# A change to a kernel

A Trainium2 kernel in raw Bass. Each change is traced through the code before it is run; then its result is given, and at the end why.

## The inputs

From the reference program:

~~~python
kernel_name = 'mk_perceiver_d2_seqx_r4_f9fba0'
~~~

The reference program's inputs, by name, type and shape:

~~~text
x: float32 [1, 256, 512]
ctx_2048: float32 [1, 4096, 512]
L0_xattn_Wq: float32 [512, 2048]
L0_xattn_Wk: float32 [512, 2048]
L0_xattn_Wv: float32 [512, 2048]
L0_xattn_Wo: float32 [2048, 512]
L0_attn_W_qkv: float32 [512, 1536]
L0_attn_W_out: float32 [512, 512]
L0_attn_b_out: float32 [512]
L0_ffn_W_up: float32 [512, 512]
L0_ffn_W_down: float32 [512, 512]
L0_ffn_W_gate: float32 [8, 512]
L0_ffn_W_expert: float32 [512, 512]
L1_xattn_W_qkv: float32 [1536, 512]
L1_xattn_W_o: float32 [512, 512]
L1_xattn_beta_q: float32 []
L1_xattn_beta_k: float32 []
L1_xattn_gate: float32 []
L1_xattn_log_tau: float32 []
L1_attn_W_qkv: float32 [512, 1536]
L1_attn_b_qkv: float32 [1536]
L1_attn_W_proj: float32 [512, 512]
L1_attn_b_proj: float32 [512]
L1_ffn_router_w: float32 [64, 512]
L1_ffn_w1: float32 [64, 192, 512]
L1_ffn_v1: float32 [64, 192, 512]
L1_ffn_w2: float32 [64, 192, 512]
~~~

## The kernel

This version passes the check below. Parts that the changes do not touch are left out, as marked.

~~~python
from contextlib import ExitStack
import numpy as np
import concourse.bass as bass
from concourse import mybir
F32 = mybir.dt.float32
F32R = mybir.dt.float32r
BF16 = mybir.dt.bfloat16
U32 = mybir.dt.uint32
ALU = mybir.AluOpType
ACT = mybir.ActivationFunctionType
AX = mybir.AxisListType
P = 128
T, D = 256, 512
TT, DT = T // P, D // P
# ... lines 15 to 32 left out
def matmuls(e, dst, terms):
    for n, (lhs, rhs) in enumerate(terms):
# ... lines 35 to 38 left out
class Steps:
    def __init__(self, sem):
        self.sem, self.count = sem, 0
    def done(self, instruction):
        self.count += 1
        instruction.then_inc(self.sem, 1)
    def wait(self, e):
        e.wait_ge(self.sem, self.count)
def build(nc, a, out):
    ctx = ExitStack()
    with ctx:
        def sems(names):
            return [ctx.enter_context(nc.semaphore(n)) for n in names.split()]
        def sb(name, shape, dt=F32, scope=ctx):
            return scope.enter_context(nc.sbuf_tensor(name, shape, dt))
        places = [0]
        def place(offset, *specs):
            places[0] += 1
            with ExitStack() as scope:
                if offset:
                    sb(f"gap{places[0]}", [P, offset // 4], F32, scope)
                return [sb(n, shape, dt, scope) for n, shape, dt in specs]
# ... lines 61 to 72 left out
        twin = ctx.enter_context(nc.psum_tensor("bank67", [P, 1024], F32))
        consts_set, = sems("consts_set")
        ln_var, ln_rstd, ln_xn, ln_turned, ln_xT, vector_step = sems("ln_var ln_rstd ln_xn ln_turned ln_xT vector_step")
        own = Steps(vector_step)
# ... lines 77 to 84 left out
        def norm_stats(e, n, i):
            own.done(e.bn_stats(stats[:, i, :], x[:, i, :]))
            own.wait(e)
            own.done(e.bn_aggr(meanvar[:, i, :], stats[:, i, :]))
            own.wait(e)
            e.tensor_scalar(vareps[:, i:i + 1], meanvar[:, i, 1:2], EPS, None, ALU.add).then_inc(ln_var, 1)
        def norm_apply(e, n, i, xn):
            e.wait_ge(ln_rstd, TT * n + i + 1)
            e.tensor_scalar(xn[:, i, :], x[:, i, :], meanvar[:, i, 0:1], rstd[:, i:i + 1], ALU.subtract, ALU.mult).then_inc(ln_xn, 1)
# ... lines 94 to 99 left out
        def stay_awake(e, bank, count):
            for _ in range(count):
                e.matmul(bank[:, 0:P], ident[:], ident[:], start=True, stop=True)
# ... lines 103 to 166 left out
        qo_value = {which: 16 * (n + 1) for n, which in enumerate(qo_order)}
        landing = {0: (0, 16), 1: (1, 16), 2: (2, 16), 3: (0, 32), 4: (2, 32), 5: (0, 48), 6: (2, 48), 7: (0, 64)}
        CTX_HALVES = (slice(0, DT // 2), slice(DT // 2, DT))
        def chunk(j):
            return slice(j * CH, (j + 1) * CH)
# ... lines 172 to 178 left out
        def of_chunk(j, m=None):
            return slice(j * CT, (j + 1) * CT) if m is None else slice(j * CT + m * CT // 2, j * CT + (m + 1) * CT // 2)
# ... lines 181 to 209 left out
        def half_place(i):
            g, k = divmod(i, 2 * DT)
            return g + 2, k // 2, slice(k % 2 * HALF, (k % 2 + 1) * HALF)
        def halves_done(i):
            return 1 + DT + i
        WV_HALVES = (slice(0, DT // 2), slice(DT // 2, DT))
# ... lines 216 to 324 left out
        def tensor_cross(e):
# ... lines 326 to 334 left out
            def project_k(h, j):
# ... lines 336 to 343 left out
                for c in range(DT):
# ... lines 345 to 347 left out
                    for m, (l, r) in enumerate(three):
                        t = e.matmul(banks[b][:], l, r, start=(c == 0 and m == 0), stop=(c == DT - 1 and m == 2))
                t.then_inc(k_projected, 1)
            def scores(h, j):
# ... lines 352 to 358 left out
                for i in range(CT):
                    kk = slice(i * P, (i + 1) * P)
                    t = matmuls(e, twin[:, i * T:(i + 1) * T], three_pass([((hi[:, kk], lo[:, kk]), (q_hi[:], q_lo[:]))]))
                t.then_inc(scored, 1)
            def project_v(u):
                g, kt = divmod(u, KVT)
                j, kk = kt // CT, slice(kt % CT * P, (kt % CT + 1) * P)
# ... lines 366 to 368 left out
                for c in range(DT):
# ... lines 370 to 374 left out
                    for m, (l, r) in enumerate(three):
# ... lines 376 to 409 left out
            def finish_head(h):
                e.wait_ge(o_moved, h + 1)
                if h < XH - 1:
                    columns_of_sums(h, slice(0, P))
# ... lines 414 to 420 left out
                if h == XH - 1:
                    columns_of_sums(h, slice(0, 1))
            e.wait_ge(consts_set, IDENT_SET)
            stay_awake(e, banks[0], 17)
# ... lines 425 to 469 left out
            stay_awake(e, banks[K_BANK], 6)
# ... lines 471 to 473 left out
        def scalar_cross(e):
# ... lines 475 to 490 left out
            def round_q(h):
# ... lines 492 to 494 left out
                e.activation(q_hi[:], banks[Q_BANK][:, 0:T], ACT.Copy, scale=Q_SCALE).then_inc(q_rounded, 1)
            def round_ctx(j):
                b, value = landing[j]
                for n, cs in enumerate(CTX_HALVES if j == 0 else (slice(0, DT),)):
# ... lines 499 to 634 left out
        def vector_cross(e):
# ... lines 636 to 648 left out
            def split_q(h):
                e.wait_ge(q_rounded, h + 1)
                e.scalar_tensor_tensor(q_lo[:], banks[Q_BANK][:, 0:T], Q_SCALE, q_hi[:].bitcast(F32),
                                       ALU.mult, ALU.subtract).then_inc(q_split, 1)
            def split_ctx(j):
                b, _ = landing[j]
                for n, cs in enumerate(CTX_HALVES if j == 0 else (slice(0, DT),)):
# ... lines 656 to 663 left out
            def keep_max(h, j):
# ... lines 665 to 671 left out
                else:
                    for two in (Sj[:, 0:2], Sj[:, 2:4]):
                        own.wait(e)
                        own.done(e.tensor_tensor(mx[:], mx[:], two, ALU.max))
                if j == NCH - 1:
                    own.wait(e)
# ... lines 678 to 681 left out
                    e.tensor_reduce(mxr[:], mx[:].rearrange("p a t -> p t a"), AX.X, ALU.max).then_inc(max_folded, 1)
            def keep_last_max():
                own.wait(e)
                e.wait_ge(max_ready, XH - 1)
                own.done(e.tensor_reduce(mxr[:], mx[:].rearrange("p a t -> p t a"), AX.X, ALU.max))
                own.wait(e)
                e.wait_ge(scored, NH)
                own.done(e.tensor_reduce(mx[:, 0, :], twin[:].rearrange("p (a t) -> p t a", t=T), AX.X, ALU.max))
                own.wait(e)
# ... lines 691 to 699 left out
            def sum_e(h, j):
# ... lines 701 to 707 left out
                else:
                    for m, two in enumerate((Sj[:, 0:2], Sj[:, 2:4])):
# ... lines 710 to 723 left out
            def move_o(h):
# ... lines 725 to 727 left out
                e.tensor_reduce(oT[:], banks[O_BANK][:].rearrange("p (a t) -> p t a", t=T), AX.X, ALU.add).then_inc(o_moved, 1)
            def fold_sum(h):
# ... lines 730 to 732 left out
                e.tensor_reduce(esum_t[:], esum[:].rearrange("p a t -> p t a"), AX.X, ALU.add).then_inc(sum_folded, 1)
# ... lines 734 to 738 left out
            def add_tile(h, i):
                e.wait_ge(y_projected, h + 1)
                e.wait_ge(sum_inverted, h + 1)
                e.scalar_tensor_tensor(x[:, i, :], banks[Y_BANKS[i]][:], small[:, i:i + 1], x[:, i, :],
                                       ALU.mult, ALU.add).then_inc(x_added, 1)
# ... lines 744 to 851 left out
            own.done(e.tensor_scalar(ones_r[:], ident[:], 0.0, 1.0, ALU.mult, ALU.add))
            own.wait(e)
# ... lines 854 to 932 left out
        def att_memory(tag):
            return place(
                WORK, (f"{tag}w_qkv", [P, 3, DT, D], F32), (f"{tag}w_out", [P, DT, D], F32), (f"{tag}b_out", [P, D], F32),
                (f"{tag}b_qk", [P, 8], F32), (f"{tag}b_v", [P, D], F32), (f"{tag}xn", [P, TT, D], F32),
                (f"{tag}qkT", [P, 8, T], F32), (f"{tag}v", [P, TT, D], F32), (f"{tag}q8", [P, 4, T], BF16), (f"{tag}k8", [P, 4, T], BF16),
                (f"{tag}v8", [P, TT, D], F32), (f"{tag}eT", [P, RING, TT * T], F32), (f"{tag}inv", [P, T], F32),
                (f"{tag}mx", [P, 2, TT, SHG], F32), (f"{tag}rest", [P, TT, SHG], F32), (f"{tag}sc", [P, 32], F32))
        att_mem = (att_memory("l0_"), att_memory("l1_"))
        w_gate, w_router = place(WORK + 82 * KB, ("w_gate", [P, DT, NE0], F32), ("w_router", [P, DT, E], F32))
        negs, negsT, ones_bf, ident_bf, ones_32 = place(
            WORK + 82 * KB + 4 * (DT * NE0 + DT * E), ("negs", [P, 2, TT, P], BF16), ("negsT", [P, 2, T], BF16),
            ("ones_bf", [P, P], BF16), ("ident_bf", [P, P], BF16), ("ones_32", [P, SHD], F32))
        att_w_in = sems("att_wq_in att_wk_in att_wv_in")
        att_wout_in, att_b_in = sems("att_wout_in att_b_in")
        ATT_B, ATT_W = (16, 64), (16, 48)
        qk_projected, qk_moved, av_projected, av_moved = sems("qk_projected qk_moved av_projected av_moved")
        mag_found, mag_max, quant_scaled, quant_mag, quant_val, quant_done = sems(
            "mag_found mag_max quant_scaled quant_mag quant_val quant_done")
        as_done, as_max, as_negs, as_turned, as_moved, as_doneT, as_raised, as_summed, as_weighed, ao_moved = sems(
            "as_done as_max as_negs as_turned as_moved as_doneT as_raised as_summed as_weighed ao_moved")
        att_out, att_added = sems("att_out att_added")
        W_BANK = twin[:, D:2 * D]
        def row_bank(r):
            return banks[r % 3][:]
        def turned_bank(r):
            return banks[3 + r][:] if r < 3 else twin[:, 0:D]
        def sum_bank(f):
            return W_BANK[:, T:2 * T] if f < 2 else banks[(0, 5)[f - 2]][:, 0:T]
        def value_bank(f):
            return W_BANK[:, 0:T] if f < 3 else banks[4][:, 0:T]
        def qk_bank(k, n):
            return banks[n][:] if k == 0 or n in (0, 2) else (banks[3][:], twin[:, 0:D])[n // 2]
        def v_bank(k, i):
            return banks[4 + i][:] if k == 0 or i == 0 else W_BANK
        OUT_OF = (banks[2], banks[1])
        QK_ORDER = ((1, 3, 5, 7), (1, 5, 3, 7))
        def head_rows(r):
            return slice(SHD * r, SHD * (r + 1))
        def project_qk(e, k, features, lo, hi):
            w = att_mem[k][0]
            for f in features:
                if f % 4 == 0:
                    e.wait_ge(att_w_in[f // 4], ATT_W[k])
                t = matmuls(e, qk_bank(k, f // 2)[:, f % 2 * T + lo:f % 2 * T + hi],
                            [(w[:, f // 4, c, f % 4 * P:(f % 4 + 1) * P], xT[:, c, lo:hi]) for c in range(DT)])
                if f % 2 and hi == T:
                    t.then_inc(qk_projected, 1)
        def project_values(e, k, i):
            w = att_mem[k][0]
            e.wait_ge(att_w_in[2], ATT_W[k])
            e.wait_ge(ln_xT, TT * (1 if k == 0 else 4) + i + 1)
            matmuls(e, v_bank(k, i), [(xT[:, c, i * P:(i + 1) * P], w[:, 2, c, :]) for c in range(DT)]).then_inc(av_projected, 1)
        def gpsimd_attention(e, k):
            e.memset(negs[:], 0.0).then_inc(consts_set, 1)
            if k == 0:
                e.memset(ones_bf[:], 1.0).then_inc(consts_set, 1)
                e.memset(ones_32[:], 1.0).then_inc(consts_set, 1)
                e.wait_ge(consts_set, IDENT_SET)
                e.tensor_copy(ident_bf[:], ident[:]).then_inc(consts_set, 1)
        def sync_attention(e, k):
            w, w_out, b_out, b_qk, b_v = att_mem[k][:5]
            tag = ("l0_", "l1_")[k]
            for n in range(3):
                if k == 0:
                    e.wait_ge(e_split, reached(TAIL + 2 * n + 1))
                else:
                    e.wait_ge(att_w_in[n], 32)
                    e.wait_ge(p_turns, NCH * (n // 2 + 1))
                e.dma_start(w[:, n], a[tag + "wqkv"][:, :, n * D:(n + 1) * D]).then_inc(att_w_in[n], 16)
            if k == 0:
                e.wait_ge(e_split, reached(NH - 1))
            e.dma_start(w_out[:], a[tag + "wout"]).then_inc(att_wout_in, 16)
            if k == 0:
                e.wait_ge(x_added, CROSS_DONE)
            e.dma_start(b_out[:], a[tag + "bout"].partition_broadcast(P)).then_inc(att_b_in, 16)
            if k == 1:
                e.dma_start(b_qk[:], a["l1_bqk"]).then_inc(att_b_in, 16)
                e.dma_start(b_v[:], a["l1_bv"].partition_broadcast(P)).then_inc(att_b_in, 16)
        def tensor_attention(e, k):
            w, w_out, _, _, _, xn, qkT, v, q8, k8, v8, eT, _, _, _, _ = att_mem[k]
            qs, ks, vs = (q8, k8, v8) if k == 0 else (qkT[:, 0:4, :], qkT[:, 4:8, :], v)
            base = SH * k
            def scores(f, heads):
                if heads[0]:
# ... lines 1017 to 1022 stand in the diff
                        t = e.matmul(row_bank(r)[:, n * T:(n + 1) * T], qs[rows, f, n * P:(n + 1) * P], ks[rows, f, :], start=True, stop=True)
                t.then_inc(as_done, 1)
            def turn_maxima(f):
                if f:
                    e.wait_ge(as_raised, base + SHG * (f - 1) + 1)
                elif k:
                    e.wait_ge(qk_moved, 4 * k + 3)
                e.wait_ge(as_negs, 4 * k + f + 1)
                for n in range(TT):
                    t = e.matmul(turned_bank(0)[:, n * P:(n + 1) * P], negs[:, f % 2, n, :], ident_bf[:], start=True, stop=True)
                t.then_inc(as_turned, 1)
            def scores_turned(f):
                e.wait_ge(as_moved, 4 * k + f + 1)
                if f:
                    e.wait_ge(as_raised, base + SHG * f)
                elif k:
                    e.wait_ge(qk_moved, 4 * (k + 1))
                for kt in range(TT):
                    for r in range(SHG):
                        rows = head_rows(r)
                        e.matmul(turned_bank(r)[:, kt * T:(kt + 1) * T], ks[rows, f, kt * P:(kt + 1) * P], qs[rows, f, :],
                                 start=True, stop=False)
                    for r in range(SHG):
                        three = slice(SHD * r, SHD * r + 3)
                        t = e.matmul(turned_bank(r)[:, kt * T:(kt + 1) * T], ones_bf[three, :], negsT[three, f % 2, :],
                                     start=False, stop=True)
                t.then_inc(as_doneT, 1)
            def weigh_group(f):
# ... lines 1051 to 1057 stand in the diff
                    e.wait_ge(ao_moved, 4 * k + 1)
                if f == 2:
                    e.wait_ge(as_max, base + SH)
                for kt in range(TT):
                    for r in range(SHG):
                        t = e.matmul(sum_bank(f)[head_rows(r)], ones_32[:], eT[:, (SHG * f + r) % RING, kt * T:(kt + 1) * T],
                                     start=(kt == 0), stop=(kt == TT - 1))
                t.then_inc(as_summed, 1)
                if f == 2:
                    e.wait_ge(ao_moved, 4 * k + 2)
                for kt in range(TT):
                    for r in range(SHG):
                        h = SHG * f + r
                        t = e.matmul(value_bank(f)[head_rows(r)], vs[:, kt, h * SHD:(h + 1) * SHD], eT[:, h % RING, kt * T:(kt + 1) * T],
                                     start=(kt == 0), stop=(kt == TT - 1))
                t.then_inc(as_weighed, 1)
            def project_out(i, c):
                e.wait_ge(ao_moved, 4 * k + c + 1)
                t = e.matmul(OUT_OF[i][:], xT[:, c, i * P:(i + 1) * P], w_out[:, c, :], start=(c == 0), stop=(c == DT - 1))
                if c == DT - 1:
                    t.then_inc(att_out, 1)
            if k == 0:
                stay_awake(e, banks[0], 12)
                norm_turn(e, 1, 0, xn, banks[0])
                stay_awake(e, banks[3], 2)
                e.wait_ge(ln_xT, TT + 1)
                project_qk(e, k, (0, 1), 0, P)
                norm_turn(e, 1, 1, xn, banks[2])
                project_qk(e, k, (2, 3), 0, P)
# ... lines 1087 to 1094 stand in the diff
                e.wait_ge(ln_xT, TT * 5)
# ... lines 1096 to 1105 stand in the diff
                e.wait_ge(qk_moved, 4 * k + 2)
                scores(0, (0, 1, 2))
                project_qk(e, k, (6,), P, T)
                scores(0, (3,))
                project_qk(e, k, (7,), P, T)
            for f in range(4):
                if f + 1 < 4:
                    if f + 1 == 2 and k:
                        e.wait_ge(qk_moved, 4 * (k + 1))
                    if f < 2 and k == 0:
                        stay_awake(e, W_BANK, (7, 2)[f])
                    scores(f + 1, (0, 1, 2))
                else:
                    e.wait_ge(as_max, base + SH)
                    e.wait_ge(att_wout_in, 16 * (k + 1))
                if f == 1 and k == 0:
                    stay_awake(e, W_BANK, 2)
                turn_maxima(f)
                if f < 2 and k == 0:
                    stay_awake(e, W_BANK, 3 - f)
                if f == 3:
                    project_out(0, 0)
                scores_turned(f)
                if f == 1 and k == 0:
                    stay_awake(e, W_BANK, 7)
                elif f == 2 and k == 0:
                    e.wait_ge(ao_moved, 1)
                    stay_awake(e, W_BANK, 3)
                if f + 1 < 4:
                    scores(f + 1, (3,))
                if f == 0 and k:
                    project_values(e, k, 1)
                if f:
                    weigh_group(f - 1)
            project_out(1, 0)
            weigh_group(3)
            project_out(0, 1)
            project_out(0, 2)
            project_out(0, 3)
# ... lines 1145 to 1150 stand in the diff
        def scalar_attention(e, k):
# ... lines 1152 to 1165 stand in the diff
                    t = e.copy(qkT[:, f - 1:f + 1, :].rearrange("p a t -> p (a t)"), qk_bank(k, f // 2))
                else:
                    for g in (f - 1, f):
                        t = e.activation(qkT[:, g, :], qk_bank(k, f // 2)[:, (g % 2) * T:(g % 2 + 1) * T], ACT.Identity, bias=b_qk[:, g:g + 1])
                t.then_inc(qk_moved, 1)
            def move_maxima(f):
                e.wait_ge(as_turned, 4 * k + f + 1)
                if f >= 2:
                    e.wait_ge(as_doneT, 4 * k + f - 1)
                e.copy(negsT[:, f % 2, :], turned_bank(0)[:, 0:T]).then_inc(as_moved, 1)
            def raise_head(f, r):
                h = SHG * f + r
                if r == 0:
                    e.wait_ge(as_doneT, 4 * k + f + 1)
# ... lines 1180 to 1186 stand in the diff
                for i in range(TT):
                    norm_move(e, 1, i, banks[2 * i][:])
            else:
                norm_move(e, 4, 1, av_bank(1))
                e.wait_ge(att_b_in, ATT_B[1])
            for f in QK_ORDER[k][0:2]:
                move_qk(f)
            if k == 0:
                scale_to_e4m3(0)
            for f in QK_ORDER[k][2:4]:
                move_qk(f)
            if k == 0:
                scale_to_e4m3(1)
# ... lines 1200 to 1219 stand in the diff
                own.wait(e)
# ... lines 1221 to 1233 stand in the diff
                e.scalar_tensor_tensor(o, m, 1.5 * 2.0 ** 14, t, ALU.max, ALU.subtract).then_inc(quant_done, 1)
            def maxima(f, heads):
                e.wait_ge(as_done, 2 * (4 * k + f) + (2 if heads[0] else 1))
                if f >= 2 and not heads[0]:
                    e.wait_ge(as_negs, 4 * k + f - 1)
                for r in heads:
                    e.tensor_reduce(mx[:, f % 2, :, r], row_bank(r).rearrange("p (n t) -> p n t", n=TT), AX.X, ALU.max).then_inc(as_max, 1)
            def split_maxima(f):
                parts = negs[:, f % 2].rearrange("p n (r c) -> p n r c", c=SHD)
                if f >= 2:
                    e.wait_ge(as_turned, 4 * k + f - 1)
                e.wait_ge(as_max, SH * k + SHG * (f + 1))
                own.done(e.tensor_scalar(parts[:, :, :, 0], mx[:, f % 2], -1.0, None, ALU.mult))
                own.wait(e)
                own.done(e.scalar_tensor_tensor(rest[:], mx[:, f % 2], -1.0, parts[:, :, :, 0], ALU.mult, ALU.subtract))
                own.wait(e)
                own.done(e.tensor_copy(parts[:, :, :, 1], rest[:]))
                own.wait(e)
                e.tensor_tensor(parts[:, :, :, 2], rest[:], parts[:, :, :, 1], ALU.subtract).then_inc(as_negs, 1)
            def normalise(f):
                e.wait_ge(as_summed, 4 * k + f + 1)
                if f < 2:
                    e.wait_ge(as_weighed, 4 * k + f + 1)
                if f:
                    e.wait_ge(ao_moved, 4 * k + f)
                own.done(e.reciprocal(inv[:], sum_bank(f)))
                own.wait(e)
                e.wait_ge(as_weighed, 4 * k + f + 1)
                e.scalar_tensor_tensor(xT[:, f, :], value_bank(f), sc[:, 5:6] if k == 0 else 1.0, inv[:],
                                       ALU.mult, ALU.mult).then_inc(ao_moved, 1)
            def add_v_bias(i):
                e.wait_ge(av_projected, TT * k + i + 1)
                e.tensor_tensor(v[:, i, :], v_bank(k, i), b_v[:], ALU.add).then_inc(av_moved, 1)
# ... lines 1267 to 1299 stand in the diff
            if k == 0:
                e.wait_ge(att_b_in, ATT_B[0])
            for i in range(TT):
                own.done(e.tensor_tensor(x[:, i, :], x[:, i, :], b_out[:], ALU.add))
            normalise(2)
            normalise(3)
            own.wait(e)
            n_norm, xn_next = ((2, xn3), (5, xn6))[k]
            for i in range(TT):
                n = TT * k + i
                e.wait_ge(att_out, n + 1)
                e.tensor_tensor(x[:, i, :], OUT_OF[i][:], x[:, i, :], ALU.add).then_inc(att_added, 1)
                e.wait_ge(att_added, n + 1)
                norm_stats(e, n_norm, i)
                norm_apply(e, n_norm, i, xn_next)
        def gpsimd_quantise(e):
            sc = att_mem[0][-1]
            for n in range(3):
                e.wait_ge(mag_found, n + 1)
                e.partition_all_reduce(sc[:, n:n + 1], sc[:, 10 + n:11 + n], P, bass.bass_isa.ReduceOp.max).then_inc(mag_max, 1)
        w_up, w_down, w_exp, _, hT, xn3, g3 = place(
            WORK, ("w_up", [P, DT, D], F32), ("w_down", [P, DT, D], F32), ("w_exp", [P, DT, D], F32),
            ("gap_wout", [P, DT * D + 2 * D + 8], F32),
            ("hT", [P, DT, T], F32), ("xn3", [P, TT, D], F32), ("g3", [P, 64], F32))
        landed = {"w_up": (wk_in, 16 * XH + 16), "w_down": (wv_in, 16 * (halves_done(2 * DT * (QUADS - 2)) + 1)), "w_exp": (wqo_in, 16 * len(qo_order) + 16),
                  "w_gate": (x_in, 32), "w_q4": (att_w_in[0], 32), "w_o4": (att_w_in[1], 32), "scalars": (att_w_in[2], 32),
                  "router": (x_in, 48)}
        up_ready, up_moved, gate_ready, gate_best, gate_neg, gate_raised = sems(
            "up_ready up_moved gate_ready gate_best gate_neg gate_raised")
        exp_ready, exp_added, down_ready, ffn_added = sems("exp_ready exp_added down_ready ffn_added")
        def sync_ffn(e):
            e.wait_ge(av_projected, TT)
            e.dma_start(w_up[:], a["w_up"]).then_inc(wk_in, 16)
            e.dma_start(w_down[:], a["w_down"]).then_inc(wv_in, 16)
            e.dma_start(w_exp[:], a["w_exp"]).then_inc(wqo_in, 16)
            e.dma_start(w_gate[:], a["w_gate"]).then_inc(x_in, 16)
        EXP_BANKS = (5, 3)
        def tensor_ffn(e):
            def gate(i):
                e.wait_ge(*landed["w_gate"])
                if i:
                    e.wait_ge(gate_best, i)
                matmuls(e, banks[2][:, 0:NE0], [(xT[:, c, i * P:(i + 1) * P], w_gate[:, c, :]) for c in range(DT)]).then_inc(gate_ready, 1)
            def expert(i):
                e.wait_ge(*landed["w_exp"])
                matmuls(e, banks[EXP_BANKS[i]][:], [(xT[:, c, i * P:(i + 1) * P], w_exp[:, c, :]) for c in range(DT)]).then_inc(exp_ready, 1)
            def down(i):
                e.wait_ge(*landed["w_down"])
                if i:
                    e.wait_ge(ffn_added, i)
                matmuls(e, banks[4][:], [(hT[:, c, i * P:(i + 1) * P], w_down[:, c, :]) for c in range(DT)]).then_inc(down_ready, 1)
            norm_turn(e, 2, 0, xn3, banks[0])
            stay_awake(e, banks[4], 2)
            e.wait_ge(ln_xT, TT * 2 + 1)
            gate(0)
            expert(0)
            norm_turn(e, 2, 1, xn3, banks[1])
            stay_awake(e, banks[4], 2)
            e.wait_ge(ln_xT, TT * 3)
            e.wait_ge(*landed["w_up"])
            for f in range(DT):
                t = matmuls(e, banks[f // 2][:, f % 2 * T:(f % 2 + 1) * T],
                            [(w_up[:, c, f * P:(f + 1) * P], xT[:, c, :]) for c in range(DT)])
                if f % 2:
                    t.then_inc(up_ready, 1)
            gate(1)
            e.wait_ge(up_moved, DT // 2)
            down(0)
            expert(1)
            down(1)
        def scalar_ffn(e):
            def weights(i):
                o = 32 * i
                e.wait_ge(gate_neg, i + 1)
                e.activation(g3[:, o + 10:o + 12], g3[:, o:o + 2], ACT.Exp, bias=g3[:, o + 8:o + 9],
                             accum_out=g3[:, o + 12:o + 13]).then_inc(gate_raised, 1)
            norm_move(e, 2, 0, banks[0][:])
            norm_move(e, 2, 1, banks[1][:])
            weights(0)
            for f in range(1, DT, 2):
# ... lines 1380 to 1382 left out
        def vector_ffn(e):
            def weights(i):
# ... lines 1385 to 1388 left out
                e.tensor_scalar(g3[:, o + 8:o + 9], g3[:, o:o + 1], -1.0, None, ALU.mult).then_inc(gate_neg, 1)
                e.wait_ge(gate_raised, i + 1)
                own.done(e.reciprocal(g3[:, o + 13:o + 14], g3[:, o + 12:o + 13]))
                own.wait(e)
                own.done(e.tensor_scalar(g3[:, o + 14:o + 16], g3[:, o + 10:o + 12], g3[:, o + 13:o + 14], None, ALU.mult))
                own.wait(e)
                own.done(e.tensor_reduce(g3[:, o + 16:o + 17], g3[:, o + 14:o + 16], AX.X, ALU.add))
                own.wait(e)
            def add_expert(i):
                e.wait_ge(exp_ready, i + 1)
                e.scalar_tensor_tensor(x[:, i, :], banks[EXP_BANKS[i]][:], g3[:, 32 * i + 16:32 * i + 17], x[:, i, :],
                                       ALU.mult, ALU.add).then_inc(exp_added, 1)
# ... lines 1401 to 1442 left out
        def strided(n):
            first = n // BPC * CH + n % BPC
            return slice(first, n // BPC * CH + CH, BPC)
        def quarter(n):
            return slice(n * NKV // QUARTERS, (n + 1) * NKV // QUARTERS)
# ... lines 1448 to 1461 left out
        def tensor_memory(e):
            def score_tile(i):
                tok = slice(i * P, (i + 1) * P)
# ... lines 1465 to 1502 left out
            def project_q4(i):
                tok = slice(i * P, (i + 1) * P)
# ... lines 1505 to 1510 left out
            stay_awake(e, twin, 2)
            project_q4(0)
            norm_turn(e, 3, 1, xn4, banks[1])
            stay_awake(e, banks[score4_bank(0)], 4)
# ... lines 1515 to 1534 left out
            project_values(e, 1, 0)
        def scalar_memory(e):
            def store(i, j):
# ... lines 1538 to 1541 left out
                e.activation(S1[:, i, chunk(j)], banks[score4_bank(n)][:], ACT.Copy, scale=col4(12)).then_inc(m_stored, 1)
# ... lines 1543 to 1558 left out
            def round_q4(i):
                tok = slice(i * P, (i + 1) * P)
# ... lines 1561 to 1563 left out
            e.activation(col4(4), col4(2), ACT.Exp, scale=-1.0).then_inc(coef_raised, 1)
# ... lines 1565 to 1586 left out
        def vector_memory(e):
            def split_q4(i):
                tok = slice(i * P, (i + 1) * P)
# ... lines 1590 to 1615 left out
            def best_of_tile(i):
                e.wait_ge(m_kept, NCH * (i + 1))
                own.done(e.tensor_reduce(best(i, 10), cand[:, i, :].rearrange("p (n k) -> p n k", k=8)[:, :, 7], AX.X, ALU.max))
                for r in range(ROUNDS):
                    own.wait(e)
                    own.done(e.max(best(i, 0, 8), cand[:, i, :]))
                    own.wait(e)
                    if r == 0:
                        e.tensor_scalar(best(i, 8), best(i, 0), -1.0, None, ALU.mult).then_inc(best_max, 1)
# ... lines 1625 to 1630 left out
                own.wait(e)
                own.done(e.tensor_copy(flags[0:1, i:i + 1], best(i, 12)[0:1, :]))
                own.wait(e)
# ... lines 1634 to 1636 left out
            def mask_tile(i):
                for n in range(QUARTERS):
                    e.wait_ge(p_raised, QUARTERS * i + n + 1)
                    e.scalar_tensor_tensor(S1[:, i, quarter(n)], S1[:, i, quarter(n)], best(i, 9), ex4[:, quarter(n)], ALU.is_ge, ALU.mult,
                                           accum_out=sums4[:, i, n:n + 1]).then_inc(p_kept, 1)
                e.wait_ge(p_kept, QUARTERS * (i + 1))
                own.done(e.tensor_reduce(best(i, 14), sums4[:, i, :], AX.X, ALU.add))
                own.wait(e)
                e.reciprocal(best(i, 15), best(i, 14)).then_inc(p_inverted, 1)
            def av_tile(i):
                e.wait_ge(m_weighed, i + 1)
                e.wait_ge(p_inverted, i + 1)
                e.tensor_scalar(av[:, i, :], banks[4 + i][:], best(i, 15), None, ALU.mult).then_inc(av_ready, 1)
# ... lines 1650 to 1661 left out
        def find_coefficient(e):
            e.wait_ge(coef_raised, 1)
            own.done(e.tensor_scalar(col4(6), col4(4), 1.0, None, ALU.add))
            own.wait(e)
            own.done(e.reciprocal(col4(7), col4(6)))
            own.wait(e)
            own.done(e.tensor_scalar(col4(8), col4(7), -1.0, 1.0, ALU.mult, ALU.add))
            own.wait(e)
            own.done(e.tensor_tensor(col4(9), col4(8), col4(1), ALU.mult))
            own.wait(e)
            own.done(e.scalar_tensor_tensor(col4(10), col4(7), col4(0), col4(9), ALU.mult, ALU.add))
            own.wait(e)
            own.done(e.tensor_scalar(col4(11), col4(10), float(D) ** -0.5, None, ALU.mult))
            own.wait(e)
            e.wait_ge(coef_raised, 2)
            e.tensor_tensor(col4(12), col4(11), col4(5), ALU.mult).then_inc(coef_ready, 1)
# ... lines 1678 to 1705 left out
        VALUES_IN = [max(value for _, sem, value in map(v_ring, range(NH)) if sem is v_in[n]) for n in range(N_ROWS)]
# ... lines 1707 to 1717 left out
        halves = (slice(0, P // 2), slice(P // 2, P))
# ... lines 1719 to 1727 left out
        def gpsimd_slots(e):
# ... lines 1729 to 1734 left out
            for n, rows in enumerate(halves):
# ... lines 1736 to 1759 left out
        def sync_moe(e):
# ... lines 1761 to 1766 left out
            for s, rows in enumerate(halves):
                e.dma_start(slot_all[rows, 0:FIRST], by_half[s, 0:FIRST].unsqueeze(0).to_broadcast([P // 2, FIRST, T])).then_inc(slots_in, 16)
            e.wait_ge(slots_in, 32)
            for s, rows in enumerate(halves):
# ... lines 1771 to 1778 left out
        def tensor_moe(e):
            def gather(c):
                if c == 0:
                    e.wait_ge(xn_split, 1)
                cols = slice(c * P, (c + 1) * P)
                for i in range(TT):
                    if c == 0:
                        e.wait_ge(sel_made, i + 1)
                    for part in (xn_hi, xn_lo):
                        t = e.matmul(gather_bank(c), part[:, i, cols], sel[:, 0, i, :], start=(i == 0 and part is xn_hi),
                                     stop=(i == TT - 1 and part is xn_lo))
                t.then_inc(gathered, 1)
            def find_gates(g):
# ... lines 1792 to 1801 left out
                for n in range(GROUP):
                    pair = slice(n * P, (n + 1) * P)
# ... lines 1804 to 1812 left out
            def up(p):
# ... lines 1814 to 1819 left out
                for c in range(DT):
                    if p == 0:
                        e.wait_ge(xg_moved, c + 1)
                    for s, rows in enumerate(halves):
# ... lines 1824 to 1837 left out
            def down(q):
# ... lines 1839 to 1843 left out
                for n in range(2):
                    for s, rows in enumerate(halves):
                        e.matmul(banks[Y_BANK[n]][rows], hidT[:, n * P + s * P // 2:n * P + (s + 1) * P // 2],
                                 ring_of[n][:, W2 + s * D:W2 + (s + 1) * D], start=True, stop=False)
                for s, rows in enumerate(halves):
                    for n, rest in enumerate(halves):
# ... lines 1850 to 1852 left out
            def spread_out(p):
                e.wait_ge(y_split, p + 1)
                e.wait_ge(selT_made, p + 1)
                for i in range(TT):
                    for part in (y_hi, y_lo):
                        t = e.matmul(banks[OUT_BANKS[i]][:], selT[:, p % 2, i * P:(i + 1) * P], part[:, p % 2, :],
                                     start=(p == 0 and part is y_hi), stop=(p == PAIRS - 1 and part is y_lo))
# ... lines 1860 to 1863 left out
            for i in range(TT):
                stay_awake(e, banks[5], 2 + i)
                norm_turn(e, 5, i, xn6, banks[i])
                stay_awake(e, banks[4], 2)
# ... lines 1868 to 1871 left out
            stay_awake(e, banks[0], 5)
# ... lines 1873 to 1875 left out
            stay_awake(e, GATHER_B, 2)
# ... lines 1877 to 1959 left out
        def vector_moe(e):
            def make_sel(g):
# ... lines 1962 to 1965 left out
                experts = slice(EPP * GROUP * g, EPP * GROUP * (g + 1))
# ... lines 1967 to 1970 left out
            def move_gates(g):
# ... lines 1972 to 1978 left out
                for s, rows in enumerate(halves):
                    e.tensor_reduce(gs[rows, g % 2, :], found[rows, :, s:2 * EPP:EPP], AX.X, ALU.add).then_inc(gates_moved, 1)
# ... lines 1981 to 1989 left out
            def make_hid(p):
# ... lines 1991 to 1998 left out
                e.scalar_tensor_tensor(h[:, main:main + P], up_b[:, FF:FF + P], gs[:, g % 2, n:n + 1], sa[:, p % 2, 0:P],
                                       ALU.mult, ALU.mult).then_inc(hid_made, 1)
                e.scalar_tensor_tensor(h[:, rest:rest + REST], up_b[:, FF + P:2 * FF], gs[:, g % 2, n:n + 1], sa[:, p % 2, P:FF],
                                       ALU.mult, ALU.mult).then_inc(hid_made, 1)
# ... lines 2003 to 2018 left out
            own.wait(e)
            for i in range(TT):
                own.done(e.match_replace(left[:, i, :], route(i, 8, 16), logit[:, i, :], -3.0e38))
                e.tensor_scalar(route(i, 0), route(i, 8), -1.0, None, ALU.mult).then_inc(route_best, 1)
            own.wait(e)
# ... lines 2024 to 2026 left out
            e.scalar_tensor_tensor(slot[:].rearrange("p i n -> p (i n)"), banks[0][:, 0:TT * E], 1.0,
                                   mask[:].rearrange("p i n -> p (i n)"), ALU.add, ALU.mult).then_inc(slot_made, 1)
# ... lines 2029 to 2033 left out
            for i in range(TT):
                e.wait_ge(route_raised, i + 1)
                own.done(e.scalar_tensor_tensor(gate_w[:, i, :], raised6[:, i, :], 1.0, mask[:, i, :], ALU.mult, ALU.mult,
                                                accum_out=route(i, 1)))
                own.wait(e)
                own.done(e.reciprocal(route(i, 2), route(i, 1)))
                own.wait(e)
                high, low_part = gate_parts[:, i, :, 0:EPP], gate_parts[:, i, :, EPP:2 * EPP]
                gates = gate_w[:, i, :].rearrange("p (n s) -> p n s", s=EPP)
                own.done(e.tensor_scalar(high, gates, route(i, 2), None, ALU.mult))
                own.wait(e)
                e.scalar_tensor_tensor(low_part, gates, route(i, 2), high.bitcast(F32), ALU.mult, ALU.subtract).then_inc(route_gate, 1)
# ... lines 2046 to 2119 left out
def kernel(**inputs):
# ... lines 2121 to 2146 left out
    for name, v in laid.items():
        v = np.ascontiguousarray(v)
        arrays[f"in_{name}"] = v
        aps[name] = nc.dram_tensor(f"in_{name}", v.shape, mybir.dt.from_np(v.dtype), kind="ExternalInput").ap()
# ... lines 2151 to 2154 left out
~~~

## The check

Each version is built for the chip and then run in the instruction-level simulator with its race detector on. The run must end, and the outputs must be finite and agree with the reference within bounds. A version can fail by a data race, a semaphore race, a deadlock, NaN or inf, wrong values, a read of memory that it has not written, or a refusal by the build. The simulator fills memory that was never written with NaN and refuses most reads of bytes that still belong to an earlier tile. The race detector takes semaphore waits and drains, with what follows from them, as order. Queue order serves between TensorE's matmuls and transposes, except in the row-tile case below; on another engine it does not order a compute instruction's write after an earlier compute instruction's read, whatever the distance. It also counts as data races, when nothing orders them, two engines on one PSUM bank and 32-partition quadrant, reads included; two matmuls from different row tiles of one tiling mode into one bank and quadrant; and two Pool instructions in which different Q7 cores both read or both write the same 16 partitions, the cores being counted from each operand's start partition. A wait on an engine's compute instruction covers its earlier compute instructions. Most reads of SBUF or PSUM bytes last written under another tensor's name are refused, padding included.

## Change 1, to the kernel above

~~~diff
--- before.py
+++ after.py
@@ -1017,6 +1017,8 @@
                     e.wait_ge(as_max, base + SHG * f + 1)
                 elif f:
                     e.wait_ge(as_max, base + SHG * f)
+                if f == 1 and k == 0:
+                    e.wait_ge(quant_done, rounded(1, 1))
                 for n in range(TT):
                     for r in heads:
                         rows = head_rows(r)
@@ -1051,7 +1053,7 @@
                 e.wait_ge(as_raised, base + SHG * (f + 1))
                 if f == 0:
                     if k == 0:
-                        e.wait_ge(quant_done, 3)
+                        e.wait_ge(quant_done, rounded(2, 0))
                     else:
                         e.wait_ge(av_moved, TT * (k + 1))
                 if f == 1:
@@ -1087,8 +1089,7 @@
                 e.wait_ge(ln_xT, TT * 2)
                 project_qk(e, k, range(4), P, T)
                 project_qk(e, k, range(4, 8), 0, T)
-                for i in range(TT):
-                    project_values(e, k, i)
+                project_values(e, k, 0)
             else:
                 norm_turn(e, 4, 1, xn, av_bank(1))
                 stay_awake(e, banks[1], 2)
@@ -1096,10 +1097,10 @@
                 project_qk(e, k, (0, 1, 4, 5, 2, 3), P, T)
             e.wait_ge(consts_set, ATT_SET[k])
             if k == 0:
-                stay_awake(e, W_BANK, 8)
-                e.wait_ge(quant_done, 2)
+                stay_awake(e, W_BANK, 6)
+                e.wait_ge(quant_done, rounded(1, 0))
                 scores(0, (0, 1, 2))
-                stay_awake(e, W_BANK, 3)
+                project_values(e, k, 1)
                 scores(0, (3,))
                 e.wait_ge(av_moved, TT)
             else:
@@ -1145,6 +1146,9 @@
             project_out(1, 1)
             project_out(1, 2)
             project_out(1, 3)
+        PIECES = ((slice(0, 4),), (slice(0, 1), slice(1, 4)), (slice(0, TT),))
+        def rounded(n, piece):
+            return sum(map(len, PIECES[:n])) + piece + 1
         def att_mags(k):
             xn, eT = att_mem[k][5], att_mem[k][11]
             return eT[:, RING - 2:RING, :].rearrange("p a b -> p (a b)"), xn[:].rearrange("p i d -> p (i d)")
@@ -1152,14 +1156,15 @@
             _, _, _, b_qk, _, _, qkT, v, _, _, _, eT, _, _, _, sc = att_mem[k]
             tensors = (qkT[:, 0:4, :], qkT[:, 4:8, :], v[:])
             def scale_to_e4m3(n):
-                t = tensors[n]
-                m = att_mags(k)[n % 2].rearrange("p (a b) -> p a b", a=t.shape[1])
                 e.wait_ge(quant_scaled, n + 1)
                 if n == 2:
-                    e.wait_ge(quant_done, 1)
-                e.activation(m, t, ACT.Copy, scale=sc[:, 22 + n:23 + n]).then_inc(quant_mag, 1)
-                e.wait_ge(quant_mag, n + 1)
-                e.activation(t, t, ACT.Copy, scale=sc[:, 6 + n:7 + n]).then_inc(quant_val, 1)
+                    e.wait_ge(quant_done, rounded(0, 0))
+                for piece, part in enumerate(PIECES[n]):
+                    t = tensors[n][:, part]
+                    m = att_mags(k)[n % 2].rearrange("p (a b) -> p a b", a=tensors[n].shape[1])[:, part]
+                    e.activation(m, t, ACT.Copy, scale=sc[:, 22 + n:23 + n]).then_inc(quant_mag, 1)
+                    e.wait_ge(quant_mag, rounded(n, piece))
+                    e.activation(t, t, ACT.Copy, scale=sc[:, 6 + n:7 + n]).then_inc(quant_val, 1)
             def move_qk(f):
                 e.wait_ge(qk_projected, 4 * k + QK_ORDER[k].index(f) + 1)
                 if k == 0:
@@ -1180,7 +1185,7 @@
                     if f >= 2:
                         e.wait_ge(as_weighed, 4 * k + f - 1)
                 if k == 0 and h == RING - 2:
-                    e.wait_ge(quant_done, 3)
+                    e.wait_ge(quant_done, rounded(2, 0))
                 e.activation(eT[:, h % RING, :], turned_bank(r), ACT.Exp,
                              scale=sc[:, 9:10] if k == 0 else A_SCALE).then_inc(as_raised, 1)
             if k == 0:
@@ -1200,20 +1205,26 @@
                 for i in range(TT):
                     e.wait_ge(av_projected, i + 1)
                     e.copy(v[:, i, :], v_bank(k, i)).then_inc(av_moved, 1)
-                scale_to_e4m3(2)
             for f in range(4):
                 move_maxima(f)
                 for r in range(SHG):
                     raise_head(f, r)
+                if f == 0 and k == 0:
+                    scale_to_e4m3(2)
         def vector_attention(e, k):
             _, _, b_out, _, b_v, xn, qkT, v, q8, k8, v8, _, inv, mx, rest, sc = att_mem[k]
             tensors = (qkT[:, 0:4, :], qkT[:, 4:8, :], v[:])
             def largest(n):
-                if n < 2:
-                    e.wait_ge(qk_moved, 2 * n + 2)
-                else:
-                    e.wait_ge(av_moved, TT)
-                e.tensor_reduce(sc[:, 10 + n:11 + n], tensors[n], AX.XY, ALU.max, apply_absolute_value=True).then_inc(mag_found, 1)
+                for m in range(2):
+                    if n < 2:
+                        e.wait_ge(qk_projected, 2 * n + m + 1)
+                        from_bank = qk_bank(0, 2 * n + m)
+                    else:
+                        e.wait_ge(av_projected, m + 1)
+                        from_bank = v_bank(0, m)
+                    own.done(e.tensor_reduce(sc[:, 13 + m:14 + m], from_bank, AX.X, ALU.max, apply_absolute_value=True))
+                own.wait(e)
+                e.tensor_tensor(sc[:, 10 + n:11 + n], sc[:, 13:14], sc[:, 14:15], ALU.max).then_inc(mag_found, 1)
             def scales(n):
                 e.wait_ge(mag_max, n + 1)
                 own.done(e.tensor_scalar(sc[:, 3 + n:4 + n], sc[:, n:n + 1], 1.0 / 448.0, None, ALU.mult))
@@ -1221,13 +1232,14 @@
                 own.done(e.reciprocal(sc[:, 6 + n:7 + n], sc[:, 3 + n:4 + n]))
                 own.wait(e)
                 e.tensor_scalar(sc[:, 22 + n:23 + n], sc[:, 6 + n:7 + n], 2.0 ** 20, None, ALU.mult).then_inc(quant_scaled, 1)
-            def round_to_e4m3(n, o):
-                t = tensors[n]
-                m = att_mags(k)[n % 2].rearrange("p (a b) -> p a b", a=t.shape[1])
-                e.wait_ge(quant_mag, n + 1)
+            def round_to_e4m3(n, piece, whole_o):
+                part = PIECES[n][piece]
+                t, o = tensors[n][:, part], whole_o[:, part]
+                m = att_mags(k)[n % 2].rearrange("p (a b) -> p a b", a=tensors[n].shape[1])[:, part]
+                e.wait_ge(quant_mag, rounded(n, piece))
                 own.done(e.tensor_scalar(m.bitcast(U32), m.bitcast(U32), 0x7F800000, 0x00400000,
                                          ALU.bitwise_and, ALU.bitwise_or))
-                e.wait_ge(quant_val, n + 1)
+                e.wait_ge(quant_val, rounded(n, piece))
                 own.wait(e)
                 own.done(e.scalar_tensor_tensor(t, m, 1.5 * 2.0 ** 14, t, ALU.max, ALU.add))
                 own.wait(e)
@@ -1267,33 +1279,35 @@
             if k == 0:
                 largest(0)
                 scales(0)
-                round_to_e4m3(0, q8[:])
+                round_to_e4m3(0, 0, q8)
                 largest(1)
                 scales(1)
                 own.done(e.tensor_tensor(sc[:, 9:10], sc[:, 3:4], sc[:, 4:5], ALU.mult))
                 own.wait(e)
                 own.done(e.tensor_scalar(sc[:, 9:10], sc[:, 9:10], A_SCALE, None, ALU.mult))
-                round_to_e4m3(1, k8[:])
-                largest(2)
+                for piece in range(2):
+                    round_to_e4m3(1, piece, k8)
             else:
                 e.wait_ge(att_b_in, ATT_B[1])
                 add_v_bias(0)
             e.wait_ge(consts_set, ATT_SET[k])
             maxima(0, (0, 1, 2))
-            if k == 0:
-                scales(2)
-                own.wait(e)
-                own.done(e.tensor_scalar(sc[:, 5:6], sc[:, 5:6], -1.0, None, ALU.mult))
             maxima(0, (3,))
             split_maxima(0)
+            if k == 0:
+                largest(2)
             for f in range(1, 4):
                 if f == 3:
                     normalise(0)
                 maxima(f, (0, 1, 2))
+                if f == 1 and k == 0:
+                    scales(2)
+                    own.wait(e)
+                    own.done(e.tensor_scalar(sc[:, 5:6], sc[:, 5:6], -1.0, None, ALU.mult))
                 maxima(f, (3,))
                 split_maxima(f)
                 if f == 1 and k == 0:
-                    round_to_e4m3(2, v8[:])
+                    round_to_e4m3(2, 0, v8)
                 if f == 1 and k:
                     add_v_bias(1)
             normalise(1)
~~~

### Trace

1. The hunks, in order.
- `scores` (PE): f == 1, k == 0 gains a wait on `quant_done` >= `rounded(1, 1)`.
- `weigh_group(0)`: 3 becomes `rounded(2, 0)`.
- `tensor_attention`, k == 0: only `project_values(e, k, 0)` stays before the scores. `project_values(e, k, 1)` (bank 5) moves between `scores(0, (0, 1, 2))` and `scores(0, (3,))`. Warm-up counts on `W_BANK` change.
- New names `PIECES` and `rounded`.
- `scale_to_e4m3` (ACT): works piece by piece on `quant_mag` and `quant_val`.
- `raise_head`: the `RING - 2` wait becomes `rounded(2, 0)`.
- `scalar_attention`: `scale_to_e4m3(2)` moves behind the four `raise_head(0, r)`.
- `largest` (DVE): reads PSUM banks through `qk_bank` and `v_bank` after `qk_projected` or `av_projected`, uses `sc` columns 13 and 14, and no longer waits on `qk_moved` or `av_moved`.
- `round_to_e4m3`: takes pieces.
- `vector_attention`: k is rounded in two pieces, `largest(2)` goes after `split_maxima(0)`, and `scales(2)` goes inside f == 1.

2. Numbers of `rounded`. The lengths of `PIECES` are 1, 2, 1. So `rounded(0, 0)` = 1, `rounded(1, 0)` = 2, `rounded(1, 1)` = 3 and `rounded(2, 0)` = 4. DVE increments `quant_done` in the order q, k piece 0, k piece 1, v, which gives 1, 2, 3, 4. `quant_mag` and `quant_val` rise on ACT in the same order. The counts agree.

3. Does `scores(0, ...)` read k8 bytes not yet written? It reads `ks[rows, 0, :]`, and piece 0 is `slice(0, 1)`, covered by `quant_done` >= 2. Group 1 needs feature 1 and waits for 3. Later groups follow on PE behind that wait. Closed.

4. Can the moved v rounding lock up? ACT's `scale_to_e4m3(2)` waits `quant_scaled` >= 3, from `scales(2)` after `maxima(1, (0, 1, 2))`. That needs `scores(1, (0, 1, 2))` on PE, which needs `as_max` >= 4 and `quant_done` >= 3. Both come from DVE before `split_maxima(0)` or from `maxima(0, ...)`, with no need of ACT's later work. GpSimd's third reduction needs `mag_found` 3, from `largest(2)`, which needs `av_projected` 2. PE issues that projection before `scores(0, (3,))`. Then `round_to_e4m3(2, 0, v8)` follows `split_maxima(1)`, which needs `scores(1, (3,))`. PE reaches it after `scores_turned(0)`, which needs `as_moved` 1, and ACT does `move_maxima(0)` first. No cycle is seen. The value of `RING` is in a left-out part; `raise_head` waits for 4 at h == RING - 2, which would lock only if that h were below 4, and the printed lines do not give it. `att_mags` puts one 1024-wide array in two slots of 512.

5. The new operands of `largest`. `tensor_reduce` on DVE takes one PSUM input `banks[n][:]`, [P, 512], and writes SBUF `sc[:, 13 + m:14 + m]`, which is legal. `sc` has 32 columns; 13 and 14 clash with none of 0-12 and 22-24. The two reductions are `own.done`, then `own.wait(e)`, then the `tensor_tensor`. In `largest(1)` column 13 is rewritten after the earlier `tensor_tensor` read it; `scales(0)` waited `mag_max` 1, which follows `mag_found` 1, so that pair is ordered.

6. Who else touches bank 0 while `largest(0)` reads it? For k == 0, `qk_bank(0, 0)` is `banks[0]`. The DVE lines are `e.wait_ge(qk_projected, 2 * n + m + 1)` = 1, then `tensor_reduce(..., from_bank, ...)`. The ACT lines in `move_qk(1)` are `e.wait_ge(qk_projected, 4 * k + QK_ORDER[k].index(f) + 1)` = 1, then `e.copy(qkT[:, 0:2, :]..., qk_bank(0, 0))`. Both wait for the same value and then both read bank 0 over all 128 partitions.

7. Does anything order the two? ACT issues `move_qk(1)` before `scale_to_e4m3(0)`, whose `quant_scaled` wait comes after the copy. DVE's `largest(0)` formerly waited `qk_moved` >= 2 and read SBUF; that wait is gone. DVE waits on nothing ACT signals until `quant_mag`, in `round_to_e4m3(0, 0, q8)`, after both reductions. The diff prints the start of `move_qk` and the listing resumes at the copy, so no unseen line lies between. The pair is unordered either way. The Trainium skill's page "PSUM — Partial Sum Buffer" states that ScalarE and VectorE reads of one bank and quadrant at the same time raise a collision, reads included, and the check counts it too.

8. The same for the other banks. With m = 1, bank 1: `qk_projected` >= 2 on DVE, and `move_qk(3)` on ACT waits for 2. Nothing separates these either.
For `largest(1)`, banks 2 and 3: ACT's `move_qk(5)` and `move_qk(7)` come after `scale_to_e4m3(0)`. DVE reaches `largest(1)` after waiting on `quant_val` 1, which comes before ACT's `move_qk(5)`. The copies are still unordered with DVE's reads.

9. `largest(2)` reads banks 4 and 5. ACT's `e.copy(v[:, i, :], v_bank(k, i))` waits only `av_projected`. The DVE read comes after `split_maxima(0)`, which waits on `as_max`, DVE's own semaphore. `maxima(0, (3,))` needs the `scores(0, (3,))` signal, and PE issues `e.wait_ge(av_moved, TT)` only after that. So no copy-to-reduction order exists here either.

10. Does PE overwrite bank 4 before `largest(2)` has read it? `scores_turned(0)` writes `turned_bank(1)` = banks[4] and `turned_bank(2)` = banks[5]. Its wait is `as_moved` >= 1, through `as_turned` 1 and `as_negs` 1, all signalled from work before `largest(2)` on DVE. PE's `av_moved` wait covers ACT's copies, not the DVE reductions. `scores(1, (0, 1, 2))` waits `as_max` 4 and `quant_done` 3, both earlier. So a PE write and a DVE read of bank 4 are unordered as well. On an unlucky schedule the v scale could also be taken from wrong data.

11. Banks 0-2 against `scores(0, ...)`: PE waits `quant_done` 2, which DVE signals after `largest(0)` and `largest(1)`. That covers the reductions, and `quant_val` covers ACT's copies. Closed. `project_values(e, k, 1)` into bank 5 repeats an earlier write target, only later; its readers wait `av_projected` 2.

12. Weighing. The faults all come from `largest` reading PSUM beside ACT and PE. The first met is bank 0, where `largest(0)` on DVE and `move_qk(1)` on ACT both start from `qk_projected` 1 with no edge between them. It holds on every schedule that the detector judges by order. Banks 1, 2, 3, 4 and 5 repeat it, and bank 4 also has a PE write. No deadlock is expected to come first. The forecast is a data race by PSUM bank conflict.

Verdict before the run: it fails with a data race (chance of passing: 4 in 100).

### Result

The version failed with a data race.

~~~text
PsumBankConflict: PSUM bank conflict (core 0): Activation READ(bank0) and the earlier DVE READ(bank0) both use PSUM bank 0, partitions 0-31, and nothing orders them: the earlier instruction is DVE instruction #1155 and engine Activation is only synchronized with DVE instructions through #1154.
Prior Instruction I-11707 : DVE TensorReduce wait:S[qk_projected]>=1 out=[dt.float32@l0_sc_set+13:[[32, 128], [1, 1]]] in=[dt.float32@bank0_set:[[512, 128], [1, 512]]] op=AluOpType.max axis=AxisListType.X apply_absolute_value=True  update:S[vector_step]++1
Current Instruction I-14951 : ACT TensorCopy wait:S[qk_projected]>=1 out=[dt.float32@l0_qkT_set:[[2048, 128], [1, 512]]] in=[dt.float32@bank0_set:[[512, 128], [1, 512]]]  update:S[qk_moved]++1
~~~

## Trying a fix

Steps 6 and 7 found this: the DVE TensorReduce and the ACT TensorCopy both wait on `qk_projected` >= 1 and read bank0. Steps 8 to 10 extend it to banks 1 to 5. Reducing the moved SBUF halves cures every pair, PE's overwrite included; waits alone would leave that one.

~~~diff
--- before.py
+++ after.py
@@ -1218,10 +1218,9 @@
                 for m in range(2):
                     if n < 2:
-                        e.wait_ge(qk_projected, 2 * n + m + 1)
-                        from_bank = qk_bank(0, 2 * n + m)
+                        e.wait_ge(qk_moved, 2 * n + m + 1)
                     else:
-                        e.wait_ge(av_projected, m + 1)
-                        from_bank = v_bank(0, m)
-                    own.done(e.tensor_reduce(sc[:, 13 + m:14 + m], from_bank, AX.X, ALU.max, apply_absolute_value=True))
+                        e.wait_ge(av_moved, m + 1)
+                    moved = tensors[n].rearrange("p a b -> p (a b)")[:, m * D:(m + 1) * D]
+                    own.done(e.tensor_reduce(sc[:, 13 + m:14 + m], moved, AX.X, ALU.max, apply_absolute_value=True))
                 own.wait(e)
                 e.tensor_tensor(sc[:, 10 + n:11 + n], sc[:, 13:14], sc[:, 14:15], ALU.max).then_inc(mag_found, 1)
~~~

`largest` no longer touches PSUM, and each half waits for the ACT copy that wrote it. ACT rescales those bytes only after `quant_scaled`, which follows the reductions. The v copies need only `av_projected`, signalled before `scores(0, (3,))`, so `av_moved` adds no cycle. The remaining risk is a second fault in the moved v rounding: `RING` is not printed, and its scratch must miss the slots of heads 0 to 3. The reuse waits make 8 slots likely. Chance of passing: 84 in 100.

The patched version passed the check.

The run confirms that the patched version passes, so `RING` caused no fault; it was not run on a chip. The patch cures the fault. It gives up reading PSUM beside ACT's copy, but keeps the two halves, the k pieces and the later v rounding. "The v copies need only `av_projected`" is false: in ACT's program they also follow `scale_to_e4m3(1)`, hence `quant_scaled` 2. "Waits alone would leave that one" holds only for DVE waits on ACT's copies: a PE wait on `mag_found` >= 3 before `scores_turned(0)` would order PE's overwrite. No run tested the v branch alone.

## Why change 1 failed

The rule comes from the check: two engines on one PSUM bank and quadrant need an order, reads included. The kernel before change 1 was protected by `e.wait_ge(qk_moved, 2 * n + 2)`, or `av_moved` for v, and an SBUF operand.

A chip would likely be harmed too. The Trainium skill's PSUM page measured ScalarE reads with VectorE reads on one bank and quadrant: an error on 20 of 20 executes, and mostly wrong data for colliding readers. Both reads here start from the same semaphore value, so an overlap is likely (this kernel was not run on a chip).

The trace in hindsight. The forecast was right, and steps 6 and 7 decided it. Recounted: `rounded` gives 1, 2, 3, 4; `as_max` 4 before `scores(1, (0, 1, 2))`; banks 0 to 3 for q and k, 4 and 5 for v.

The result settles bank 0 only. Steps 8 and 9 (banks 1 to 5) and step 10 (PE's `scores_turned(0)` writing bank 4 during `largest(2)`) follow from the printed waits, but no message names them. Step 10 lists banks 4 and 5 as written by `scores_turned(0)`, but steps 10 and 12 conclude for bank 4 alone; by the same waits the conflict with PE holds for bank 5, which is `turned_bank(2)` and `v_bank(0, 1)`. The patched version has none of them, because `largest` reads SBUF there. Step 4 left `RING` open, its value being left out; the patched version keeps that wait and ends, so it does not lock.

To carry over. When a reduction is moved from an SBUF copy to the PSUM bank itself, look for another engine that reads the bank with no order against the reduction, as when both start from the same semaphore value, and for the next matmul that overwrites it; two reads of one bank and quadrant by ScalarE and VectorE need an order as well.
